# A change to a kernel

A Trainium2 kernel in raw Bass. Each change is traced through the code before it is run; then its result is given, and at the end why.

## The inputs

From the reference program:

~~~python
kernel_name = 'mk_adaln_ffn_d2_seqx_r4_870a35'
~~~

The reference program's inputs, by name, type and shape:

~~~text
x: float32 [4, 512, 512]
fside_BxSxS_0: float32 [4, 512, 512]
cond_512: float32 [4, 128]
L0_cond_w: float32 [512]
L0_cond_u: float32 [512]
L0_ffn_gate_w: float32 [16, 512]
L0_ffn_w1: float32 [16, 352, 512]
L0_ffn_w2: float32 [16, 512, 352]
L0_ffn_w3: float32 [16, 352, 512]
L0_ffn_sw1: float32 [704, 512]
L0_ffn_sw2: float32 [512, 704]
L0_ffn_sw3: float32 [704, 512]
L1_cond_w: float32 [512]
L1_cond_u: float32 [512]
L1_ffn_w1: float32 [2048, 512]
L1_ffn_b1: float32 [2048]
L1_ffn_ln_g: float32 [2048]
L1_ffn_ln_b: float32 [2048]
L1_ffn_w2: float32 [512, 2048]
L1_ffn_b2: float32 [512]
~~~

## The kernel

This version passes the check below. Parts that the changes do not touch are left out, as marked.

~~~python
from contextlib import ExitStack
import concourse.bass as bass
from concourse import mybir
P = 128
F32 = mybir.dt.float32
F32R = mybir.dt.float32r
BF16 = mybir.dt.bfloat16
I32 = mybir.dt.int32
ALU = mybir.AluOpType
ACT = mybir.ActivationFunctionType
AX_X = mybir.AxisListType.X
B, T, C = 4, 512, 512
CK = C // P
TT = T // P
NT = B * TT
E, TOPK = 16, 2
F = 352
FT = 3
SF = 704
SFT = 6
INNER = 2048
IK = INNER // P
NBLK = (B * T * TOPK + E * (P - 1)) // P
# ... lines 24 to 28 left out
def ds(i, n=1):
    return bass.ds(i, n)
def f32(ap):
    return ap.bitcast(F32)
def build(nc, xT, kT, x, cond, wu, gate, sw13, sw2, w13, w2, w1p, w2p, b1, lng, lnb, b2, out,
          xslots, yslots, yshared, upto=5):
    with ExitStack() as ctx:
# ... lines 36 to 38 left out
        def region(nbytes):
            at = top[0]
            top[0] += nbytes + (-nbytes % 32)
            return at
        def at(name, shape, dt, offset):
            return nc.alloc_sbuf_tensor_at(name, shape, dt, offset=offset)
# ... lines 45 to 49 left out
        def place(offset, tensors):
            got = []
            for name, shape, dt in tensors:
                got.append(at(name, shape, dt, offset))
                offset += size(shape, dt) + (-size(shape, dt) % 64)
            return got, offset
# ... lines 56 to 60 left out
        decay = keep("decay", [P, 2, B, CK], F32)
        wu_sb = keep("wu_sb", [P, 4, CK], F32)
        probs = keep("probs", [P, NT, E], F32)
# ... lines 64 to 68 left out
        turn = keep("turn", [1, NBLK + 1], I32)
        unit_out = keep("unit_out", [P, B, CK], F32)
        unit_u = keep("unit_u", [P, B, CK], F32)
        wscale = keep("wscale", [P, 2], F32)
        A = region(2 * 4 * (2 * CK * SF + SFT * C))
        Bx = region(2 * 2 * CK * T * 4)
        Ch = region(2 * SFT * T * 4)
        D = region(NT * C * 4)
        W = region(40960)
        Y = region(2 * C * 4)
        assert top[0] <= nc.sbuf_usable_end, (top[0], nc.sbuf_usable_end)
# ... lines 80 to 95 stand in the diff
        class Sems:
            def __init__(self, ctx_, tag):
                self.ctx, self.tag, self.made = ctx_, tag, {}
            def __getitem__(self, name):
                if name not in self.made:
                    self.made[name] = self.ctx.enter_context(nc.semaphore(f"{self.tag}_{name}"))
                return self.made[name]
        with ExitStack() as st:
            s = Sems(st, "c")
            (cond_sb, ea, tf, dfac, ofac), _ = place(A, [
                ("cond_sb", [P, B], F32), ("ea", [P, 2, CK], F32), ("tf", [P, B], F32), ("dfac", [P, B], F32),
# ... lines 107 to 110 left out
            def _(sp):
                sp.dma_start(cond_sb[:], cond).then_inc(s["small_in"], 16)
                sp.dma_start(wu_sb[:], wu).then_inc(s["small_in"], 16)
# ... lines 114 to 123 left out
            def _(pe):
                pe.wait_ge(s["small_in"], 32)
                pe.wait_ge(s["tables"], 1)
                pe.matmul(ps_c[:, 0:B], ones[:], cond_sb[:], start=True, stop=True).then_inc(s["cond_sum"], 1)
            @block.scalar
            def _(act):
                act.wait_ge(s["small_in"], 32)
                wv = wu_sb[:].rearrange("p (l k) c -> p l k c", k=2)[:, :, 0, :]
                act.activation(ea[:], wv, ACT.Exp).then_inc(s["exp_w"], 1)
                act.wait_ge(s["exp_w"], 1)
                act.activation(ea[:], ea[:], ACT.Exp, scale=-1.0).then_inc(s["exp_w"], 1)
                act.wait_ge(s["cond_sum"], 1)
                act.activation(tf[:], ps_c[:, 0:B], ACT.Exp, scale=-1.0).then_inc(s["exp_s"], 1)
            @block.vector
            def _(dve):
# ... lines 139 to 141 left out
                dve.reciprocal(tf[:], tf[:]).then_inc(s["tf"], 1)
                dve.wait_ge(s["tf"], 2)
                dve.tensor_scalar(dfac[:], tf[:], 0.5, 0.5, ALU.mult, ALU.add).then_inc(s["tf"], 1)
                dve.tensor_scalar(ofac[:], tf[:], 0.2, 0.8, ALU.mult, ALU.add).then_inc(s["tf"], 1)
                dve.wait_ge(s["tf"], 3)
                dve.wait_ge(s["exp_w"], 2)
                for b in range(B):
                    dve.tensor_scalar(decay[:, :, b, :], ea[:], dfac[:, b:b + 1], None, ALU.mult).then_inc(s["decay"], 1)
# ... lines 150 to 200 stand in the diff
                for j in range(2):
                    dve.tensor_tensor_scan(bw[:, j, ::-1], d.to_broadcast([P, T]), ev[:, p, j, ::-1], 0.0,
                                           ALU.mult, ALU.add).then_inc(s["step"], 1)
                dve.wait_ge(s["step"], steps * u + 4)
                dve.scalar_tensor_tensor(out=fw[:, :, 0:T - 1], in0=bw[:, :, 1:T], scalar=d, in1=fw[:, :, 0:T - 1],
                                         op0=ALU.mult, op1=ALU.add).then_inc(s["step"], 1)
                dve.wait_ge(s["uv_ready"], u + 1)
# ... lines 208 to 227 stand in the diff
            return
# ... lines 229 to 236 stand in the diff
                ("s2h", [P, SFT, C], F32R), ("s2l", [P, SFT, C], F32R)])
# ... lines 238 to 248 stand in the diff
            ps_y = st.enter_context(nc.psum_tensor("ps_y", [P, 2, C], F32))
            ps_lg = ps_l[:, 0:TT * E].rearrange("p (t e) -> p t e", e=E)
            block = st.enter_context(nc.Block())
            pieces = [(sw13[w, c], s13h[:, w, c], s13l[:, w, c], P, SF) for w in range(2) for c in range(CK)]
            for f in range(SFT):
                rows = min(P, SF - f * P)
                pieces.append((sw2[f * P:f * P + rows], s2h[0:rows, f], s2l[0:rows, f], rows, C))
# ... lines 256 to 288 stand in the diff
            def _(pool):
# ... lines 290 to 451 stand in the diff
                        r = rows_of(f)
                        hi, lo = hh[0:r, f, t * P:(t + 1) * P], hl[0:r, f, t * P:(t + 1) * P]
                        for i, (l_, r_) in enumerate(((hi, s2h[0:r, f]), (hi, s2l[0:r, f]), (lo, s2h[0:r, f]))):
                            last = pe.matmul(ps_y[:, t % 2], l_, r_, start=(f == 0 and i == 0),
# ... lines 456 to 480 stand in the diff
            s = Sems(st, "r")
            NW = 2 * NPIECE
            (raw,), _ = place(A, [("raw", [P, NW, PIECE], F32)])
            tables, end = place(Ch, [
                ("below", [P, P], BF16), ("ones_b", [P, P], BF16), ("mask", [P, NT, E], BF16),
                ("index16", [P, E], F32), ("full", [P, NT], F32), ("block_no", [1, NBLK + 1], F32),
                ("top", [P, NT], F32), ("cand", [P, NT, E], F32), ("chosen", [P, TOPK, NT, E], F32),
                ("rank", [P, NT, E], F32), ("many", [P, E, NT], F32), ("blocks", [P, E], F32),
                ("ends", [P, E], F32), ("first", [P, E], F32), ("slotf", [P, TOPK, NT], F32),
                ("count", [P, E], F32), ("past", [1, NBLK + 1, E], F32), ("owner", [1, NBLK + 1], F32),
                ("change", [1, NBLK + 1], F32), ("changes", [1, NBLK + 1], F32),
# ... lines 492 to 496 left out
            ps_r = st.enter_context(nc.psum_tensor("ps_r", [P, NT, E], F32))
            ps_n = st.enter_context(nc.psum_tensor("ps_n", [P, 512], F32))
# ... lines 499 to 505 left out
            def _(pool):
# ... lines 507 to 517 left out
                for t in range(NT):
                    for k in range(TOPK):
                        pool.indirect_dma_start(
                            xslots, bass.IndirectOffsetOnAxis(ap=slot[:, k, t:t + 1], axis=0),
                            tok[:, t], None).then_inc(s["scattered"], 16)
                pool.wait_ge(s["scattered"], 16 * NT * TOPK)
            @block.scalar
            def _(act):
                act.wait_ge(s["centred"], 1)
                act.activation(probs[:], probs[:], ACT.Exp).then_inc(s["exped"], 1)
# ... lines 528 to 533 left out
                for m in range(NW):
                    act.wait_ge(s["rounded"], m + 1)
                    wq = (w1q if m < NPIECE else w2q)[:, m % NPIECE]
                    act.activation(wq, raw[:, m], ACT.Copy, bias=-ROUND).then_inc(s["ternary"], 1)
            @block.tensor
            def _(pe):
# ... lines 540 to 542 left out
                for t in range(NT - 1):
                    last = pe.matmul(ps_r[:, t + 1:NT], ones_b[:], mask[:, t].unsqueeze(1).to_broadcast([P, NT - 1 - t, E]),
                                     start=False, stop=t == NT - 2, skip_group_check=True)
                for t in range(NT):
                    last = pe.matmul(ps_n[:, 0:E], ones_b[:], mask[:, t], start=t == 0, stop=t == NT - 1)
# ... lines 548 to 617 left out
        with ExitStack() as st:
# ... lines 619 to 627 left out
            (rawu, rawd, rows_in, hid, gatev, ah, al, bh, bl, ev, uv, fw, bw), end = place(Ch, [
# ... lines 629 to 634 left out
                ("fw1", [P, 2, T], F32), ("bw1", [P, 2, T], F32)])
            assert end <= W, (end, W)
            (k_in,), end = place(W + 32768, [("k_in1", [P, 2, T], F32)])
            assert end <= Y
            ps_x = st.enter_context(nc.psum_tensor("ps_x", [P, CK, P], F32))
            ps_h = st.enter_context(nc.psum_tensor("ps_h", [P, 4, P], F32))
            ps_1 = st.enter_context(nc.psum_tensor("ps_1", [P, 512], F32))
            ps_3 = st.enter_context(nc.psum_tensor("ps_3", [P, 512], F32))
            ps_o = st.enter_context(nc.psum_tensor("ps_o", [P, 2, C], F32))
            block = st.enter_context(nc.Block())
            decay1 = decay[:, 1].rearrange("p b c -> p (b c)")
# ... lines 646 to 652 stand in the diff
            def every_block(eng, body):
                R = 2 * PER
                for i in range(R):
                    body(i, i % 2, i // PER, i % PER)
                with eng.Fori(1, NBLK // R) as j:
                    for i in range(R):
                        body(R * j + i, i % 2, 2 * j + i // PER, i % PER)
                for i in range(R * (NBLK // R), NBLK):
                    body(i, i % 2, i // PER, i % PER)
            def is_first(i):
                return type(i) is int and i == 0
# ... lines 664 to 674 left out
            def _(sp):
                def weights(i, before):
                    e = sp.value_load(block_expert[0:1, ds(i)], min_val=0, max_val=E - 1)
                    for j in range(NU):
                        if not is_first(i):
                            sp.wait_ge(*lo_count(before, j))
                        sp.dma_start(rawu[:, j], w13[ds(e), j].rearrange("a p n -> p (a n)")).then_inc(s[f"wu_in{j}"], 16)
                    for j in range(ND):
                        if not is_first(i):
                            sp.wait_ge(s["pool_lo"], NG * before + NU - NV + j + 1)
                        sp.dma_start(rawd[0:rows(j), j], w2[ds(e), j * P:j * P + rows(j)].rearrange("a p n -> p (a n)")).then_inc(s[f"wd_in{j}"], 16)
# ... lines 686 to 689 left out
            def _(pool):
                def split(i, n):
                    for j in range(NV, NU):
                        pool.wait_ge(s["wu_hi"], NU * n + j + 1)
                        pool.tensor_tensor(buffer(wul, n, j), rawu[:, j], f32(buffer(wuh, n, j)), ALU.subtract).then_inc(s["pool_lo"], 1)
                    for j in range(ND):
                        r = rows(j)
                        pool.wait_ge(s["wd_hi"], ND * n + j + 1)
                        pool.tensor_tensor(buffer(wdl, n, j)[0:r], rawd[0:r, j], f32(buffer(wdh, n, j)[0:r]), ALU.subtract).then_inc(s["pool_lo"], 1)
# ... lines 699 to 702 left out
            def _(act):
                def rows_load(i, p, first):
                    if not first:
                        act.wait_ge(s["x_turned"], i - 1)
                    act.dma_start(rows_in[:, p], xslots[ds(i * P, P)]).then_inc(s[f"rows_in{p}"], 16)
                def k_load(u, p, first):
                    if not first:
                        act.wait_ge(s["uv_ready"], u - 1)
                    act.dma_start(k_in[:, p], k_units[ds(u)].rearrange("a p t -> p (a t)")).then_inc(s[f"k_in{p}"], 16)
# ... lines 712 to 726 left out
                def evict(i, p):
                    act.wait_ge(s["down_done"], i + 2)
                    if type(i) is not int or i >= 2:
                        act.wait_ge(s[f"y_out{p}"], 8 * (i - p))
                    act.activation(y_sb[:, p], ps_o[:, p], ACT.Copy).then_inc(s["y_evicted"], 1)
                    act.wait_ge(s["y_evicted"], i + 1)
                    act.dma_start(yslots[ds(i * P, P)], y_sb[:, p]).then_inc(s[f"y_out{p}"], 16)
# ... lines 734 to 739 left out
                def split_down(i, n):
                    for j in range(ND):
                        r = rows(j)
                        act.wait_ge(s[f"wd_in{j}"], 16 * (n + 1))
                        if j == 0 and not is_first(i):
                            act.wait_ge(s["down_done"], i)
                        act.activation(buffer(wdh, n, j)[0:r], rawd[0:r, j], ACT.Copy).then_inc(s["wd_hi"], 1)
                def body(i, p, u, part):
# ... lines 748 to 760 left out
                    act.wait_ge(s["up_done"], i + 2)
# ... lines 762 to 781 left out
                act.wait_ge(s["y_out0"], 16 * ((NBLK + 1) // 2))
                act.wait_ge(s["y_out1"], 16 * (NBLK // 2))
            @block.vector
            def _(dve):
                def a_lo(i, p):
                    dve.wait_ge(s["a_hi"], i + 1)
                    dve.tensor_tensor(al[:, p], ps_x[:], f32(ah[:, p]), ALU.subtract).then_inc(s["a_lo"], 1)
                def b_lo(i):
                    dve.wait_ge(s["b_hi"], i + 1)
                    dve.tensor_tensor(bl[:], ps_h[:, 0:FT], f32(bh[:]), ALU.subtract).then_inc(s["b_lo"], 1)
                def hidden(i):
                    dve.wait_ge(s["silu"], i + 1)
                    if not is_first(i):
                        dve.wait_ge(s["h_turned"], i)
                    dve.tensor_tensor(hid[:, 0:F], gatev[:], ps_3[:, 0:F], ALU.mult).then_inc(s["hidden"], 1)
                def w_lo(i, n):
                    for j in range(NV):
                        dve.wait_ge(s["wu_hi"], NU * n + j + 1)
# ... lines 800 to 805 stand in the diff
                def scan(u, to, j, back):
                    d = decay1[:, ds(u)].to_broadcast([P, T])
                    o, i_ = (to[:, j, ::-1], ev[:, j, ::-1]) if back else (to[:, j], ev[:, j])
                    dve.tensor_tensor_scan(o, d, i_, 0.0, ALU.mult, ALU.add).then_inc(s["step"], 1)
                def early(u, p, part):
                    if part == 0:
                        dve.wait_ge(s["exped"], 2 * u + 1)
                        dve.tensor_tensor(ev[:, 0], ev[:, 1], k_in[:, p], ALU.mult).then_inc(s["ev_ready"], 1)
                        scan(u, fw, 1, False)
                        dve.wait_ge(s["ev_ready"], u + 1)
                        scan(u, fw, 0, False)
                    if part == 1:
                        scan(u, bw, 0, True)
# ... lines 819 to 827 stand in the diff
                    if part == 1:
                        dve.wait_ge(s["exped"], 2 * u + 2)
                        dve.tensor_tensor(uv[:, 0], uv[:, 1], k_in[:, p], ALU.mult).then_inc(s["uv_ready"], 1)
                        dve.wait_ge(s["uv_ready"], u + 1)
                        dve.wait_ge(s["step"], STEPS * u + 5)
                        dve.tensor_tensor(fw[:], fw[:], uv[:], ALU.add).then_inc(s["step"], 1)
# ... lines 834 to 845 stand in the diff
                        changed = dve.value_load(fresh[0:1, ds(i + 1)], min_val=0, max_val=1)
                        n = dve.value_load(turn[0:1, ds(i + 1)], min_val=0, max_val=E - 1)
                    if not is_first(i):
                        b_lo(i - 1)
                    if not is_last(i):
# ... lines 851 to 853 left out
                    if part == 0 and not is_first(u):
# ... lines 855 to 858 left out
                dve.memset(hid[:, F:FT * P], 0.0).then_inc(s["up_done"], 1)
                dve.memset(hid[:, 0:F], 0.0).then_inc(s["down_done"], 1)
# ... lines 861 to 868 left out
            def _(pe):
                def turn_x(i, p):
# ... lines 871 to 873 left out
                    for c in range(CK):
                        last = pe.transpose(ps_x[:, c], rows_in[:, p, c * P:(c + 1) * P], ident[:])
                    last.then_inc(s["x_turned"], 1)
                def turn_h(i):
                    pe.wait_ge(s["hidden"], i + 1)
                    if not is_first(i):
                        pe.wait_ge(s["b_lo"], i)
                    for f in range(FT):
                        last = pe.transpose(ps_h[:, f], hid[:, f * P:(f + 1) * P], ident[:])
                    last.then_inc(s["h_turned"], 1)
                def up(i, p, n):
                    pe.wait_ge(s["a_lo"], i + 1)
                    for c in range(CK):
                        pe.wait_ge(*lo_count(n, c))
                        for w, ps in enumerate((ps_1, ps_3)):
                            hi, lo = (buffer(v, n, c)[:, w * F:(w + 1) * F] for v in (wuh, wul))
                            for k, (l_, r_) in enumerate(((ah, hi), (ah, lo), (al, hi))):
                                last = pe.matmul(ps[:, 0:F], l_[:, p, c], r_, start=(c == 0 and k == 0),
                                                 stop=(c == CK - 1 and k == 2))
                    last.then_inc(s["up_done"], 1)
                def down(i, p, n):
                    pe.wait_ge(s["b_lo"], i + 1)
                    pe.wait_ge(s["pool_lo"], NG * n + NG)
                    if type(i) is not int or i >= 2:
                        pe.wait_ge(s["y_evicted"], i - 1)
                    for f in range(FT):
                        r = rows(f)
                        hi, lo = (buffer(v, n, f)[0:r] for v in (wdh, wdl))
                        for k, (l_, r_) in enumerate(((bh, hi), (bh, lo), (bl, hi))):
                            last = pe.matmul(ps_o[:, p], l_[0:r, f], r_, start=(f == 0 and k == 0),
                                             stop=(f == FT - 1 and k == 2))
                    last.then_inc(s["down_done"], 1)
# ... lines 906 to 927 left out
        (alpha, quant1, ssq, amax1, half, minus1, consts), _ = place(Y, [
            ("alpha", [P, NT], F32), ("quant1", [P, NT], F32), ("ssq", [P, NT], F32),
            ("amax1", [P, NT], F32), ("half", [P, NT], F32), ("minus1", [P, NT], F32),
            ("consts", [P, 6], F32)])
        with ExitStack() as st:
# ... lines 933 to 938 left out
            ps_r = st.enter_context(nc.psum_tensor("ps_r4", [P, 2, CK, P], F32))
# ... lines 940 to 960 left out
            def _(pe):
                for t in range(NT):
                    wait(pe, s["mixed"], t - 1)
                    for c in range(CK):
                        last = pe.transpose(ps_r[:, t % 2, c], ratio[:, CK * (t // TT) + c, (t % TT) * P:(t % TT + 1) * P], ident[:])
# ... lines 966 to 985 left out
                    dve.tensor_tensor(z1[:, t], sig[:, t % 2], ps_r[:, t % 2].rearrange("p c n -> p (c n)"), ALU.mult).then_inc(s["mixed"], 1)
# ... lines 987 to 1015 left out
        with ExitStack() as st:
# ... lines 1017 to 1028 left out
            ps_q = st.enter_context(nc.psum_tensor("ps_q", [P, CK, P], BF16))
            ps_i = st.enter_context(nc.psum_tensor("ps_i", [P, INNER], F32))
            ps_k = st.enter_context(nc.psum_tensor("ps_k", [P, 2, IK // 2, P], BF16))
            ps_z = st.enter_context(nc.psum_tensor("ps_z", [P, C], F32))
# ... lines 1033 to 1100 left out
            def _(act):
                def step(t, p):
                    if there(t + 1):
                        wait(act, s["xq"], t + 1)
                        act.activation(moved1[:], z1[:, ds(t + 1)].rearrange("p a n -> p (a n)"), ACT.Copy, bias=ROUND,
                                       scale=quant1[:, ds(t + 1)]).then_inc(s["moved1"], 1)
# ... lines 1107 to 1179 left out
            def _(pe):
                def step(t, p):
                    if there(t + 1):
                        pe.wait_ge(s["xq"], t + 2)
                        wait(pe, s["xqT"], t + 1)
                        for c in range(CK):
                            last = pe.transpose(ps_q[:, c], xq[:, c * P:(c + 1) * P], ident_b[:])
# ... lines 1187 to 1189 left out
                        for n in range(INNER // C):
                            for c in range(CK):
                                last = pe.matmul(ps_i[:, n * C:(n + 1) * C], xqT[:, 1 - p, c],
                                                 w1q[:, 2 * c + n // 2, (n % 2) * C:(n % 2 + 1) * C], start=c == 0, stop=c == CK - 1)
                        last.then_inc(s["up_done"], 1)
                    if there(t - 1):
                        pe.wait_ge(s["hq"], t)
                        wait(pe, s["hqT"], t - 1)
                        for k in range(IK):
                            last = pe.transpose(ps_k[:, k // 8, k % 8], hq[:, k * P:(k + 1) * P], ident_b[:])
# ... lines 1200 to 1202 left out
                        for k in range(IK):
                            last = pe.matmul(ps_z[:], hqT[:, k], w2q[:, k // 2, (k % 2) * C:(k % 2 + 1) * C],
# ... lines 1205 to 1243 left out
    args.append(nc.dram_tensor("xslots", (SLOTS, C), F32, kind="Internal").ap())
    args.append(nc.dram_tensor("yslots", (SLOTS, C), F32, kind="Internal").ap())
    args.append(nc.dram_tensor("yshared", (NT, P, C), F32, kind="Internal").ap())
# ... lines 1247 to 1249 left out
~~~

## The check

Each version is built for the chip and then run in the instruction-level simulator with its race detector on. The run must end, and the outputs must be finite and agree with the reference within bounds. A version can fail by a data race, a semaphore race, a deadlock, NaN or inf, wrong values, a read of memory that it has not written, or a refusal by the build. The simulator fills memory that was never written with NaN and refuses most reads of bytes that still belong to an earlier tile.

## Change 1, to the kernel above

~~~diff
--- before.py
+++ after.py
@@ -80,16 +80,6 @@
         ratio = at("ratio", [P, B * CK, T], F32, Bx)
         (w1q, w2q), _ = place(W, [("w1q", [P, NPIECE, PIECE], BF16), ("w2q", [P, NPIECE, PIECE], BF16)])
         y_sb = at("y_sb", [P, 2, C], F32, Y)
-        def wkv_buffers(tag, at_):
-            bufs, _ = place(at_, [
-                (f"k_in{tag}", [P, 2, T], F32),
-                (f"x_in{tag}", [P, 2, T], F32),
-                (f"ev{tag}", [P, 2, 2, T], F32),
-                (f"uv{tag}", [P, 2, 2, T], F32),
-                (f"fw{tag}", [P, 2, T], F32),
-                (f"bw{tag}", [P, 2, T], F32),
-                (f"mixed{tag}", [P, 2, T], F32)])
-            return bufs
         def wait(eng, sem, value):
             if type(value) is not int or value > 0:
                 eng.wait_ge(sem, value)
@@ -150,51 +140,45 @@
                 dve.wait_ge(s["tf"], 4)
                 dve.tensor_copy(unit_out[:], ofac[:].unsqueeze(2).to_broadcast([P, B, CK])).then_inc(s["decay"], 1)
                 dve.tensor_copy(unit_u[:], wu_sb[:, 3].unsqueeze(1).to_broadcast([P, B, CK])).then_inc(s["decay"], 1)
-        def wkv(layer, s, bufs):
+        NUNIT = CK * B
+        def wkv(s, bufs):
             k_in, x_in, ev, uv, fw, bw, mixed = bufs
-            with_x = layer == 0
-            def load(sp, b, c, first):
-                p = c % 2
-                u = CK * b + c
-                if not first:
-                    sp.wait_ge(s["uv_ready"], u - 1)
-                sp.dma_start(k_in[:, p], kT[ds(b), c].rearrange("a p t -> p (a t)")).then_inc(s[f"k_in{p}"], 16)
-                if with_x:
-                    if not first:
-                        sp.wait_ge(s["mixed_ready"], u - 1)
-                    sp.dma_start(x_in[:, p], xT[ds(b), c].rearrange("a p t -> p (a t)")).then_inc(s[f"x_in{p}"], 16)
-            def landed(b, c):
-                return 16 * (2 * b + c // 2 + 1)
-            def prep_dve(dve, b, c):
-                p = c % 2
-                dve.wait_ge(s[f"k_in{p}"], landed(b, c))
+            def load(sp, u):
+                b, c, p = u // CK, u % CK, u % 2
+                wait(sp, s["uv_ready"], u - 1)
+                sp.dma_start(k_in[:, p], kT[b, c]).then_inc(s[f"k_in{p}"], 16)
+                wait(sp, s["mixed_ready"], u - 1)
+                sp.dma_start(x_in[:, p], xT[b, c]).then_inc(s[f"x_in{p}"], 16)
+            def landed(u):
+                return 16 * (u // 2 + 1)
+            def prep_dve(dve, u):
+                p = u % 2
+                dve.wait_ge(s[f"k_in{p}"], landed(u))
                 dve.tensor_scalar(ev[:, p, 1], k_in[:, p], 30.0, None, ALU.min).then_inc(s["k_clipped"], 1)
-                dve.tensor_scalar(uv[:, p, 1], k_in[:, p], wu_sb[:, 2 * layer + 1, c:c + 1], 30.0,
+                dve.tensor_scalar(uv[:, p, 1], k_in[:, p], wu_sb[:, 1, u % CK:u % CK + 1], 30.0,
                                   ALU.add, ALU.min).then_inc(s["uk_clipped"], 1)
-            def prep_act(act, b, c):
-                p, u = c % 2, CK * b + c
+            def prep_act(act, u):
+                p = u % 2
                 act.wait_ge(s["k_clipped"], u + 1)
                 act.activation(ev[:, p, 1], ev[:, p, 1], ACT.Exp).then_inc(s["ek_ready"], 1)
                 act.wait_ge(s["uk_clipped"], u + 1)
                 act.activation(uv[:, p, 1], uv[:, p, 1], ACT.Exp).then_inc(s["eu_ready"], 1)
-                if with_x:
-                    act.wait_ge(s[f"x_in{p}"], landed(b, c))
-                    act.activation(x_in[:, p], x_in[:, p], ACT.Exp, scale=-1.0).then_inc(s["ex"], 1)
-                    act.wait_ge(s["ex"], 2 * u + 1)
-                    act.activation(x_in[:, p], x_in[:, p], ACT.Copy, bias=1.0).then_inc(s["ex"], 1)
-            def prep_pool(pool, b, c):
-                p, u = c % 2, CK * b + c
+                act.wait_ge(s[f"x_in{p}"], landed(u))
+                act.activation(x_in[:, p], x_in[:, p], ACT.Exp, scale=-1.0).then_inc(s["ex"], 1)
+                act.wait_ge(s["ex"], 2 * u + 1)
+                act.activation(x_in[:, p], x_in[:, p], ACT.Copy, bias=1.0).then_inc(s["ex"], 1)
+            def prep_pool(pool, u):
+                p = u % 2
                 pool.wait_ge(s["ek_ready"], u + 1)
                 pool.tensor_tensor(ev[:, p, 0], ev[:, p, 1], k_in[:, p], ALU.mult).then_inc(s["ev_ready"], 1)
                 pool.wait_ge(s["eu_ready"], u + 1)
                 pool.tensor_tensor(uv[:, p, 0], uv[:, p, 1], k_in[:, p], ALU.mult).then_inc(s["uv_ready"], 1)
-            def mix_dve(dve, b, c, first):
-                p, u = c % 2, CK * b + c
-                d = decay[:, layer, ds(b), c]
+            def mix_dve(dve, u):
+                b, c, p = u // CK, u % CK, u % 2
+                d = decay[:, 0, b, c:c + 1]
                 steps = 8
                 dve.wait_ge(s["ev_ready"], u + 1)
-                if not (first and c == 0):
-                    dve.wait_ge(s["mixed_ready"], u)
+                wait(dve, s["mixed_ready"], u)
                 for j in range(2):
                     dve.tensor_tensor_scan(fw[:, j], d.to_broadcast([P, T]), ev[:, p, j], 0.0,
                                            ALU.mult, ALU.add).then_inc(s["step"], 1)
@@ -208,20 +192,15 @@
                 dve.wait_ge(s["step"], steps * u + 5)
                 dve.tensor_tensor(fw[:], fw[:], uv[:, p], ALU.add).then_inc(s["step"], 1)
                 dve.wait_ge(s["step"], steps * u + 6)
-                if with_x:
-                    dve.wait_ge(s["ex"], 2 * u + 2)
-                    dve.scalar_tensor_tensor(out=fw[:, 1], in0=fw[:, 1], scalar=1e-8, in1=x_in[:, p],
-                                             op0=ALU.max, op1=ALU.mult).then_inc(s["step"], 1)
-                else:
-                    dve.tensor_scalar(fw[:, 1], fw[:, 1], 1e-8, None, ALU.max).then_inc(s["step"], 1)
+                dve.wait_ge(s["ex"], 2 * u + 2)
+                dve.scalar_tensor_tensor(out=fw[:, 1], in0=fw[:, 1], scalar=1e-8, in1=x_in[:, p],
+                                         op0=ALU.max, op1=ALU.mult).then_inc(s["step"], 1)
                 dve.wait_ge(s["step"], steps * u + 7)
                 dve.reciprocal(fw[:, 1], fw[:, 1]).then_inc(s["step"], 1)
                 dve.wait_ge(s["step"], steps * u + 8)
-                if not first:
-                    dve.wait_ge(s["mixed_read" if with_x else "turned"], u - 1)
-                    if with_x:
-                        dve.wait_ge(s["x_lo"], u - 1)
-                dve.scalar_tensor_tensor(out=mixed[:, p], in0=fw[:, 0], scalar=unit_out[:, ds(b), c], in1=fw[:, 1],
+                wait(dve, s["mixed_read"], u - 1)
+                wait(dve, s["x_lo"], u - 1)
+                dve.scalar_tensor_tensor(out=mixed[:, p], in0=fw[:, 0], scalar=unit_out[:, b, c:c + 1], in1=fw[:, 1],
                                          op0=ALU.mult, op1=ALU.mult).then_inc(s["mixed_ready"], 1)
             return load, prep_dve, prep_act, prep_pool, mix_dve
         if upto < 1:
@@ -229,8 +208,14 @@
         tok = at("tok", [P, NT, C], F32, D)
         with ExitStack() as st:
             s = Sems(st, "m")
-            bufs = wkv_buffers("0", W)
-            load, prep_dve, prep_act, prep_pool, mix_dve = wkv(0, s, bufs)
+            bufs, _ = place(W, [
+                ("k_in", [P, 2, T], F32), ("x_in", [P, 2, T], F32),
+                ("ev", [P, 2, 2, T], F32),
+                ("uv", [P, 2, 2, T], F32),
+                ("fw", [P, 2, T], F32),
+                ("bw", [P, 2, T], F32),
+                ("mixed", [P, 2, T], F32)])
+            load, prep_dve, prep_act, prep_pool, mix_dve = wkv(s, bufs)
             mixed = bufs[-1]
             (s13h, s13l, s2h, s2l), _ = place(A, [
                 ("s13h", [P, 2, CK, SF], F32R), ("s13l", [P, 2, CK, SF], F32R),
@@ -238,11 +223,12 @@
             (xh, xl), _ = place(Bx, [("xh", [P, 2, CK, T], F32R), ("xl", [P, 2, CK, T], F32R)])
             (hh, hl), _ = place(Ch, [("hh", [P, SFT, T], F32R), ("hl", [P, SFT, T], F32R)])
             stage = at("stage", [P, 4, SF], F32, D + 8 * C * 4)
-            zero = at("zero", [P, C], F32, Ch)
+            zero = at("zero", [P, C], F32, D + (NT - 1) * C * 4)
+            CLEAR = 5
             gate_sb = at("gate_sb", [P, CK, E], F32, top[0])
             hbase = top[0] + CK * E * 4
-            (th, hf), hend = place(hbase, [("th", [P, T], F32), ("hf", [P, T], F32)])
-            assert hend <= nc.sbuf_usable_end, (hend, nc.sbuf_usable_end)
+            hf = at("hf", [P, 2, T], F32, hbase)
+            th = at("th", [P, 2, T], F32, Y)
             ps_t = st.enter_context(nc.psum_tensor("ps_t", [P, TT, P], F32))
             ps_l = st.enter_context(nc.psum_tensor("ps_l", [P, 512], F32))
             ps_u = st.enter_context(nc.psum_tensor("ps_u", [P, 2, 2, T], F32))
@@ -256,33 +242,31 @@
             cut = [0, 4, 8, 12, len(pieces)]
             def rows_of(f):
                 return min(P, SF - f * P)
+            def tiles_of(b, c):
+                return (2 * c, 2 * c + 1) if b and 2 * c < SFT else ()
             @block.sync
             def _(sp):
                 sp.dma_start(gate_sb[:], gate).then_inc(s["gate_in"], 16)
-                load(sp, 0, 0, True)
-                load(sp, 0, 1, True)
+                load(sp, 0)
+                load(sp, 1)
                 for n, (src, _, _, rows, cols) in enumerate(pieces):
                     if n >= 4:
                         sp.wait_ge(s["piece_lo"], n - 3)
                     sp.dma_start(stage[0:rows, n % 4, 0:cols], src).then_inc(s[f"piece_in{n % 4}"], 16)
-                    if n == 5:
-                        load(sp, 0, 2, False)
-                    if n == 9:
-                        load(sp, 0, 3, False)
-                def store(b, t):
-                    y = TT * b + t
-                    sp.wait_ge(s["y_evicted"], y + 1)
-                    sp.dma_start(yshared[ds(y)].rearrange("a p n -> p (a n)"), y_sb[:, t % 2]).then_inc(s[f"y_out{t % 2}"], 16)
+                    if n in (3, 7, 11):
+                        load(sp, n // 4 + 2)
                 sp.wait_ge(s["zero"], 1)
-                sp.dma_start(xslots.rearrange("(n p) c -> p n c", p=P),
-                             zero[:].unsqueeze(1).to_broadcast([P, NBLK, C])).then_inc(s["cleared"], 16)
-                with sp.Fori(1, B) as b:
-                    for c in range(CK):
-                        load(sp, b, c, False)
+                for b in range(1, B + 1):
+                    for u in range(5 if b == 1 else CK * b + 3, min(CK * (b + 1) + 3, NUNIT)):
+                        load(sp, u)
+                        n = min(CLEAR, NBLK - CLEAR * (u - 5))
+                        if n > 0:
+                            sp.dma_start(xslots.rearrange("(n p) c -> p n c", p=P)[:, CLEAR * (u - 5):CLEAR * (u - 5) + n],
+                                         zero[:].unsqueeze(1).to_broadcast([P, n, C])).then_inc(s["cleared"], 16)
                     for t in range(TT):
-                        store(b - 1, t)
-                for t in range(TT):
-                    store(B - 1, t)
+                        y = TT * (b - 1) + t
+                        sp.wait_ge(s["y_evicted"], y + 1)
+                        sp.dma_start(yshared[y], y_sb[:, t % 2]).then_inc(s[f"y_out{t % 2}"], 16)
                 for p in range(2):
                     sp.wait_ge(s[f"y_out{p}"], 16 * NT // 2)
             @block.gpsimd
@@ -290,162 +274,134 @@
                 def x_lo(b, c):
                     u = CK * b + c
                     pool.wait_ge(s["x_hi"], u + 1)
-                    pool.tensor_tensor(xl[:, ds(b % 2), c].rearrange("p a t -> p (a t)"), mixed[:, c % 2],
-                                       f32(xh[:, ds(b % 2), c].rearrange("p a t -> p (a t)")), ALU.subtract).then_inc(s["x_lo"], 1)
+                    pool.tensor_tensor(xl[:, b % 2, c], mixed[:, c % 2], f32(xh[:, b % 2, c]), ALU.subtract).then_inc(s["x_lo"], 1)
                 def h_lo(b, f):
                     n = SFT * b + f
                     r = rows_of(f)
                     pool.wait_ge(s["h_hi"], n + 1)
-                    pool.tensor_tensor(hl[0:r, f], hf[0:r], f32(hh[0:r, f]), ALU.subtract).then_inc(s["h_lo"], 1)
+                    pool.tensor_tensor(hl[0:r, f], hf[0:r, f % 2], f32(hh[0:r, f]), ALU.subtract).then_inc(s["h_lo"], 1)
                 pool.memset(zero[:], 0.0).then_inc(s["zero"], 1)
-                prep_pool(pool, 0, 0)
-                for c in range(CK):
-                    if c + 1 < CK:
-                        prep_pool(pool, 0, c + 1)
-                    for n in range(cut[c], cut[c + 1]):
-                        _, hi, lo, rows, cols = pieces[n]
-                        pool.wait_ge(s["piece_hi"], n + 1)
-                        pool.tensor_tensor(lo, stage[0:rows, n % 4, 0:cols], f32(hi), ALU.subtract).then_inc(s["piece_lo"], 1)
-                    x_lo(0, c)
-                with pool.Fori(1, B) as b:
-                    prep_pool(pool, b, 0)
+                prep_pool(pool, 0)
+                prep_pool(pool, 1)
+                for b in range(B + 1):
                     for c in range(CK):
-                        if c + 1 < CK:
-                            prep_pool(pool, b, c + 1)
-                        if c > 0:
-                            h_lo(b - 1, 2 * c - 2)
-                            h_lo(b - 1, 2 * c - 1)
-                        x_lo(b, c)
-                for f in range(SFT):
-                    h_lo(B - 1, f)
+                        if b < B:
+                            x_lo(b, c)
+                        if CK * b + c + 2 < NUNIT:
+                            prep_pool(pool, CK * b + c + 2)
+                        for n in range(cut[c], cut[c + 1]) if b == 0 else ():
+                            _, hi, lo, rows, cols = pieces[n]
+                            pool.wait_ge(s["piece_hi"], n + 1)
+                            pool.tensor_tensor(lo, stage[0:rows, n % 4, 0:cols], f32(hi), ALU.subtract).then_inc(s["piece_lo"], 1)
+                        for f in tiles_of(b, c):
+                            h_lo(b - 1, f)
             @block.scalar
             def _(act):
-                def x_hi(b, c, first):
+                def x_hi(b, c):
                     u = CK * b + c
                     act.wait_ge(s["mixed_ready"], u + 1)
-                    if not first:
-                        act.wait_ge(s["up_done"], SFT * (b - 1))
-                    act.activation(xh[:, ds(b % 2), c].rearrange("p a t -> p (a t)"), mixed[:, c % 2], ACT.Copy).then_inc(s["x_hi"], 1)
+                    wait(act, s["up_done"], SFT * (b - 1))
+                    act.activation(xh[:, b % 2, c], mixed[:, c % 2], ACT.Copy).then_inc(s["x_hi"], 1)
                     act.wait_ge(s["turned"], u + 1)
-                    act.activation(tok[:, ds(TT * b, TT), c * P:(c + 1) * P], ps_t[:], ACT.Copy).then_inc(s["tok_ready"], 1)
-                def hidden(b, f, first):
+                    if b == B - 1 and c == 0:
+                        act.wait_ge(s["cleared"], 16 * -(-NBLK // CLEAR))
+                    act.activation(tok[:, TT * b:TT * (b + 1), c * P:(c + 1) * P], ps_t[:], ACT.Copy).then_inc(s["tok_ready"], 1)
+                def tanh(b, f):
                     n = SFT * b + f
                     r = rows_of(f)
                     act.wait_ge(s["up_done"], n + 1)
-                    act.activation(th[0:r], ps_u[0:r, f % 2, 0], ACT.Tanh, scale=0.5).then_inc(s["tanh"], 1)
+                    if f < 2:
+                        wait(act, s[f"y_out{f}"], 16 * 2 * b)
+                    act.activation(th[0:r, f % 2], ps_u[0:r, f % 2, 0], ACT.Tanh, scale=0.5).then_inc(s["tanh"], 1)
+                def h_hi(b, f):
+                    n = SFT * b + f
+                    r = rows_of(f)
                     act.wait_ge(s["hidden"], n + 1)
-                    if not first:
-                        act.wait_ge(s["down_done"], TT * b)
-                    act.activation(hh[0:r, f], hf[0:r], ACT.Copy).then_inc(s["h_hi"], 1)
-                def evict(b, t, first):
+                    wait(act, s["down_done"], TT * b)
+                    act.activation(hh[0:r, f], hf[0:r, f % 2], ACT.Copy).then_inc(s["h_hi"], 1)
+                def evict(b, t):
                     y = TT * b + t
                     act.wait_ge(s["down_done"], y + 1)
-                    if not first:
-                        act.wait_ge(s[f"y_out{t % 2}"], 16 * (2 * b + t // 2))
+                    wait(act, s[f"y_out{t % 2}"], 16 * (2 * b + t // 2))
                     act.activation(y_sb[:, t % 2], ps_y[:, t % 2], ACT.Copy).then_inc(s["y_evicted"], 1)
-                prep_act(act, 0, 0)
-                for c in range(CK):
-                    if c + 1 < CK:
-                        prep_act(act, 0, c + 1)
-                    for n in range(cut[c], cut[c + 1]):
-                        _, hi, _, rows, cols = pieces[n]
-                        act.wait_ge(s[f"piece_in{n % 4}"], 16 * (n // 4 + 1))
-                        act.activation(hi, stage[0:rows, n % 4, 0:cols], ACT.Copy).then_inc(s["piece_hi"], 1)
-                    x_hi(0, c, True)
-                def batch(b, first):
-                    prep_act(act, b, 0)
+                prep_act(act, 0)
+                prep_act(act, 1)
+                for b in range(B + 1):
                     for c in range(CK):
-                        if c + 1 < CK:
-                            prep_act(act, b, c + 1)
-                        if c > 0:
-                            hidden(b - 1, 2 * c - 2, first)
-                            hidden(b - 1, 2 * c - 1, first)
-                        x_hi(b, c, first)
-                    for t in range(TT):
-                        evict(b - 1, t, first and t < 2)
-                act.wait_ge(s["cleared"], 16)
-                batch(1, True)
-                with act.Fori(2, B) as b:
-                    batch(b, False)
-                for f in range(SFT):
-                    hidden(B - 1, f, False)
-                for t in range(TT):
-                    evict(B - 1, t, False)
+                        if b < B:
+                            x_hi(b, c)
+                        if CK * b + c + 2 < NUNIT:
+                            prep_act(act, CK * b + c + 2)
+                        for n in range(cut[c], cut[c + 1]) if b == 0 else ():
+                            _, hi, _, rows, cols = pieces[n]
+                            act.wait_ge(s[f"piece_in{n % 4}"], 16 * (n // 4 + 1))
+                            act.activation(hi, stage[0:rows, n % 4, 0:cols], ACT.Copy).then_inc(s["piece_hi"], 1)
+                        for f in tiles_of(b, c):
+                            tanh(b - 1, f)
+                        for f in tiles_of(b, c):
+                            h_hi(b - 1, f)
+                        if b and c == CK - 1:
+                            for t in range(TT):
+                                evict(b - 1, t)
             @block.vector
             def _(dve):
-                def hidden(b, f, first):
+                def hidden(b, f):
                     n = SFT * b + f
                     r = rows_of(f)
                     dve.wait_ge(s["tanh"], n + 1)
-                    dve.scalar_tensor_tensor(out=th[0:r], in0=th[0:r], scalar=1.0, in1=ps_u[0:r, f % 2, 0],
+                    dve.scalar_tensor_tensor(out=th[0:r, f % 2], in0=th[0:r, f % 2], scalar=1.0, in1=ps_u[0:r, f % 2, 0],
                                              op0=ALU.add, op1=ALU.mult).then_inc(s["silu"], 1)
                     dve.wait_ge(s["silu"], n + 1)
-                    if not first:
-                        dve.wait_ge(s["h_lo"], n)
-                    dve.scalar_tensor_tensor(out=hf[0:r], in0=th[0:r], scalar=0.5, in1=ps_u[0:r, f % 2, 1],
+                    wait(dve, s["h_lo"], n - 1)
+                    dve.scalar_tensor_tensor(out=hf[0:r, f % 2], in0=th[0:r, f % 2], scalar=0.5, in1=ps_u[0:r, f % 2, 1],
                                              op0=ALU.mult, op1=ALU.mult).then_inc(s["hidden"], 1)
-                def logits(b):
-                    dve.wait_ge(s["mixed_read"], CK * (b + 1))
-                    dve.tensor_copy(probs[:, ds(TT * b, TT), :], ps_lg).then_inc(s["logits_read"], 1)
-                prep_dve(dve, 0, 0)
-                for c in range(CK):
-                    if c + 1 < CK:
-                        prep_dve(dve, 0, c + 1)
-                    mix_dve(dve, 0, c, c < 2)
-                logits(0)
-                def batch(b, first):
-                    prep_dve(dve, b, 0)
+                prep_dve(dve, 0)
+                prep_dve(dve, 1)
+                mix_dve(dve, 0)
+                for b in range(B + 1):
                     for c in range(CK):
-                        if c + 1 < CK:
-                            prep_dve(dve, b, c + 1)
-                        if c > 0:
-                            hidden(b - 1, 2 * c - 2, first and c == 1)
-                            hidden(b - 1, 2 * c - 1, False)
-                        mix_dve(dve, b, c, False)
-                    logits(b)
-                batch(1, True)
-                with dve.Fori(2, B) as b:
-                    batch(b, False)
-                for f in range(SFT):
-                    hidden(B - 1, f, False)
+                        u = CK * b + c
+                        if u + 2 < NUNIT:
+                            prep_dve(dve, u + 2)
+                        if u + 1 < NUNIT:
+                            mix_dve(dve, u + 1)
+                        for f in tiles_of(b, c):
+                            hidden(b - 1, f)
+                        if c == CK - 1 and b < B:
+                            dve.wait_ge(s["mixed_read"], u + 1)
+                            dve.tensor_copy(probs[:, TT * b:TT * (b + 1), :], ps_lg).then_inc(s["logits_read"], 1)
             @block.tensor
             def _(pe):
-                def turn(b, c, first_unit, first_batch):
+                def turn(b, c):
                     u = CK * b + c
                     m = mixed[:, c % 2]
                     pe.wait_ge(s["mixed_ready"], u + 1)
-                    if not first_unit:
-                        pe.wait_ge(s["tok_ready"], u)
+                    wait(pe, s["tok_ready"], u)
                     for t in range(TT):
                         last = pe.transpose(ps_t[:, t], m[:, t * P:(t + 1) * P], ident[:])
                     last.then_inc(s["turned"], 1)
-                    if c == 0 and not first_batch:
-                        pe.wait_ge(s["logits_read"], b)
+                    if c == 0:
+                        wait(pe, s["logits_read"], b)
                     for t in range(TT):
                         last = pe.matmul(ps_lg[:, t], m[:, t * P:(t + 1) * P], gate_sb[:, c], start=(c == 0 and t == 0),
                                          stop=(c == CK - 1 and t == TT - 1), skip_group_check=True)
-                        if t == TT - 1:
-                            last.then_inc(s["mixed_read"], 1)
-                def up(b, f, first):
+                    last.then_inc(s["mixed_read"], 1)
+                def up(b, f):
                     n = SFT * b + f
                     r = rows_of(f)
-                    if f % 2 == 0 and not first:
-                        pe.wait_ge(s["hidden"], n)
+                    wait(pe, s["hidden"], n - 1)
                     if f == 0:
                         pe.wait_ge(s["x_lo"], CK * (b + 1))
                     for w in range(2):
                         for c in range(CK):
                             hi, lo = s13h[:, w, c, f * P:f * P + r], s13l[:, w, c, f * P:f * P + r]
-                            rh = xh[:, ds(b % 2), c].rearrange("p a t -> p (a t)")
-                            rl = xl[:, ds(b % 2), c].rearrange("p a t -> p (a t)")
-                            for i, (l_, r_) in enumerate(((hi, rh), (hi, rl), (lo, rh))):
-                                last = pe.matmul(ps_u[0:r, f % 2, w], l_, r_, start=(c == 0 and i == 0),
+                            for i, (l_, r_) in enumerate(((hi, xh), (hi, xl), (lo, xh))):
+                                last = pe.matmul(ps_u[0:r, f % 2, w], l_, r_[:, b % 2, c], start=(c == 0 and i == 0),
                                                  stop=(c == CK - 1 and i == 2))
                     last.then_inc(s["up_done"], 1)
-                def down(b, t, first):
+                def down(b, t):
                     y = TT * b + t
-                    if not first:
-                        pe.wait_ge(s["y_evicted"], y - 1)
+                    wait(pe, s["y_evicted"], y - 1)
                     if t == 0:
                         pe.wait_ge(s["h_lo"], SFT * (b + 1))
                     for f in range(SFT):
@@ -456,25 +412,17 @@
                                              stop=(f == SFT - 1 and i == 2))
                     last.then_inc(s["down_done"], 1)
                 pe.wait_ge(s["gate_in"], 16)
-                for c in range(CK):
-                    turn(0, c, c == 0, True)
-                pe.wait_ge(s["piece_lo"], len(pieces))
-                def batch(b, first):
+                for b in range(B + 1):
                     for c in range(CK):
-                        turn(b, c, False, False)
-                        if c < CK - 1:
-                            up(b - 1, 2 * c, first and c == 0)
-                            up(b - 1, 2 * c + 1, first and c == 0)
-                        else:
+                        if b < B:
+                            turn(b, c)
+                        if b == 1 and c == 0:
+                            pe.wait_ge(s["piece_lo"], len(pieces))
+                        for f in tiles_of(b, c):
+                            up(b - 1, f)
+                        if b and c == CK - 1:
                             for t in range(TT):
-                                down(b - 1, t, first and t < 2)
-                batch(1, True)
-                with pe.Fori(2, B) as b:
-                    batch(b, False)
-                for f in range(SFT):
-                    up(B - 1, f, False)
-                for t in range(TT):
-                    down(B - 1, t, False)
+                                down(b - 1, t)
         if upto < 2:
             return
         with ExitStack() as st:
@@ -646,7 +594,6 @@
             out1 = unit_out[:].rearrange("p b c -> p (b c)")
             u1 = unit_u[:].rearrange("p b c -> p (b c)")
             k_units = kT.rearrange("b c p t -> (b c) p t")
-            NUNIT = B * CK
             assert PER * NUNIT >= NBLK > PER * (NUNIT - 1)
             def rows(j):
                 return min(P, F - j * P)
@@ -800,6 +747,8 @@
                         dve.tensor_tensor(buffer(wul, n, j), rawu[:, j], f32(buffer(wuh, n, j)), ALU.subtract).then_inc(s["vec_lo"], 1)
                 STEPS = 8
                 def clip(u, p):
+                    if not is_first(u):
+                        dve.wait_ge(s["step"], STEPS * (u - 1) + 6)
                     dve.wait_ge(s[f"k_in{p}"], 8 * (u - p) + 16)
                     dve.tensor_scalar(ev[:, 1], k_in[:, p], 30.0, None, ALU.min).then_inc(s["clipped"], 1)
                     dve.tensor_scalar(uv[:, 1], k_in[:, p], u1[:, ds(u)], 30.0, ALU.add, ALU.min).then_inc(s["clipped"], 1)
@@ -819,9 +768,8 @@
                         dve.wait_ge(s["step"], STEPS * u + 4)
                         dve.scalar_tensor_tensor(out=fw[:, :, 0:T - 1], in0=bw[:, :, 1:T], scalar=decay1[:, ds(u)],
                                                  in1=fw[:, :, 0:T - 1], op0=ALU.mult, op1=ALU.add).then_inc(s["step"], 1)
-                    if part == 2:
-                        dve.wait_ge(s["step"], STEPS * u + 7)
-                        dve.reciprocal(fw[:, 1], fw[:, 1]).then_inc(s["step"], 1)
+                    if part == 2 and (type(u) is not int or u < NUNIT - 1):
+                        clip(u + 1, 1 - p)
                 def late(u, p, part):
                     if part == 0:
                         scan(u, bw, 1, True)
@@ -834,12 +782,12 @@
                         dve.wait_ge(s["step"], STEPS * u + 6)
                         dve.tensor_scalar(fw[:, 1], fw[:, 1], 1e-8, None, ALU.max).then_inc(s["step"], 1)
                     if part == 2:
+                        dve.wait_ge(s["step"], STEPS * u + 7)
+                        dve.reciprocal(fw[:, 1], fw[:, 1]).then_inc(s["step"], 1)
                         dve.wait_ge(s["step"], STEPS * u + 8)
                         dve.scalar_tensor_tensor(out=ratio[:, ds(u)].rearrange("p a t -> p (a t)"), in0=fw[:, 0],
                                                  scalar=out1[:, ds(u)], in1=fw[:, 1],
                                                  op0=ALU.mult, op1=ALU.mult).then_inc(s["ratio"], 1)
-                        if type(u) is not int or u < NUNIT - 1:
-                            clip(u + 1, 1 - p)
                 def body(i, p, u, part):
                     pu = (p - part) % 2
                     if not is_last(i):
~~~

### Trace

1. The diff, in its order.
   - `wkv_buffers` goes; the same list, minus the tag, is placed at W in block "m".
   - `wkv` loses `layer` and `first`. It takes u, with p = u % 2, and `wait` skips values of 0 or less.
   - `zero` moves from Ch to D + 15·2048. `hf` becomes [P,2,T] at hbase, and `th` becomes [P,2,T] at Y, over `y_sb`.
   - SP: loads run further ahead and the single xslots clear becomes several of 5 blocks, all unrolled.
   - Pool, ACT, DVE and PE: loops over b in 0..4 and c in 0..3. Preparation runs two units ahead and the mix one ahead. `tanh` and `h_hi` are split.
   - `NUNIT` is defined earlier.
   - Expert block: `clip(u+1)` moves from late part 2 to early part 2 with a new `step` wait. The reciprocal moves from early part 2 to late part 2.

2. Space. W holds 4096+4096+8192+8192+3·4096 = 36864 bytes, within 40960. `hf` is 4096 bytes where `th` and `hf` together were 4096. `th` is 4096, exactly region Y. `stage` covers D+16384 to D+27648 and `zero` covers D+30720 to D+32768, so they are disjoint inside D.

3. Clearing. NBLK = 6128//128 = 47, and CLEAR = 5 needs ten DMAs. SP at b=1 runs u=5..10 and at b=2 u=11..14. At u=14, n = min(5, 2) = 2, and at u=15 n is negative. The total is 160, equal to `16 * -(-NBLK // CLEAR)`. Does `tok` overwrite `zero` too soon? Tile 15 is written only for b=3, and ACT waits for 160 at c=0 before it. Only the full total is awaited, so partial counts from several DMAs in flight do no harm.

4. Can that wait deadlock? The tenth clear follows `load(14)`, which needs `mixed_ready` 13 and `uv_ready` 13. `mix_dve(12)` is at DVE step 11, `prep_act(12)` at ACT step 10 and `prep_pool(12)` at Pool step 10. ACT blocks only at step 12. SP reaches the b=2 loads after stores y=0..3, which need ACT step 7 evictions. Those need h_lo 6 and turned 8, neither of which needs load 11. The path is open.

5. Start-up. SP issues loads 0 and 1, pieces 0..3, then `load(2)`, which needs `mixed_ready` 1 from `mix_dve(0)`. Units 0 and 1 are prepared before the loops. ACT does x_hi(0), prep_act(2), pieces 0..3. Piece 7 needs piece_lo 4, which Pool gives in c=0, and then comes load(3). Piece 11 needs 8, and then load(4), required by ACT in c=2 before pieces 8..11. Piece 13 needs 10, and load(5) follows before ACT's pieces 12 and 13. No cycle forms.

6. Later batches. `load(15)` is in SP's b=3, after stores 4..7 from ACT step 11, and ACT needs it at step 13. Eviction y=6 waits for store y=4. That store stands behind load(14), which needs DVE step 11, ACT step 10 and Pool step 10. At b=4, `range(19, 16)` is empty and stores 12..15 follow. The final 128 on each `y_out` is eight stores.

7. Input and pair buffers. `load(u)` overwrites `k_in[p]` after `uv_ready` u-1, meaning Pool finished u-2. Pool itself waited for both clips, so the DVE reads are done. `x_in[p]` waits for mixed u-1. `prep_dve(u+2)` overwrites `ev[:, p, 1]` and `uv[:, p, 1]` after `mix_dve(u)`, which waited for ev_ready, uv_ready and step 8u+6. Pool writes `ev[:, p, 0]` after `ek_ready` u+3, which follows the same clip. `mixed[p]` waits for mixed_read and x_lo at u-1, and x_lo follows x_hi. All closed.

8. `th` over `y_sb`. C = T = 512, so the halves coincide. `tanh(b, 0)` waits for y_out0 ≥ 32b, exactly two stores per parity per earlier batch. For f=2, ACT has passed `h_hi` of f=0 and f=1, so DVE has finished reading `th`. Eviction comes after `h_hi(b, 5)` waited for hidden 6b+6. Can two stores of one parity share a semaphore in flight? Eviction y+2 waits for store y in full, so no.

9. `hf` and PSUM. `hidden` for n waits for h_lo n-1, the reader of the same half at n-2. `up` waits for hidden n-1, the last reader of ps_u half n-2. tanh(1) reads half 1 while DVE works on half 0, in other banks. Tanh of tile 2 follows hidden ≥ 2. The Trainium skill's PSUM page requires guarding by bank, and each half and w is one 2 KiB bank. ps_t, ps_l, ps_u and ps_y use 1+1+4+2 = 8 banks.

10. `xh` and `hh`. x_hi(b) waits for up_done 6(b-1), so batch b-2 is finished. Batch b-1 uses the other half. h_hi waits for down_done 4b. `up` waits for x_lo 4(b+1), and piece_lo 14 precedes the first `up`. turn(b,0) waits for logits_read b, and DVE gives it after mixed_read 4b. DVE's preceding mix_dve(4b) needs only mixed_read 4b-1. Closed.

11. Expert-block steps. PER = 3. Steps 1 and 2 are forward scans, 3 and 4 backward scans, 5 the shifted sum, 6 adding `uv`, 7 the max; all are issued by the end of part 1. `clip(u+1)` waits for 8u+6, so the last readers of `ev` and `uv` have finished. In late part 2 the reciprocal waits for 8u+7 and gives 8u+8, and the ratio waits for it. The count stays 8.

12. Does `early(u+1)` overwrite `fw` while the ratio reads it? Formerly the clip came after the ratio and its Exp gated the scans. Now the clip no longer covers that. The ratio is still ahead on the same VectorE queue, which the Trainium skill's TensorE page calls strict FIFO for VectorE. That is issue order, and the VectorE page denies safety only for a read after a write. The lines under `if part == 0 and not is_first(u):`, where a wait on `ratio` could stand, are left out. This remains a small open risk.

13. `clip(u+1, 1-p)` needs its `k_in` load in the same part-2 body as before, only earlier. `k_load(u+1)` itself waits for uv_ready u, already given by unit u-1. Where ACT issues it is left out. Unit 15 has blocks 45 and 46 only, and its part 2 finish is in left-out lines. The former reciprocal and ratio needed both helpers there, and early part 2 at u=15 now does nothing.

14. The riskiest printed accesses are `tok` over `zero`, closed by the `cleared` wait of 160, and `th` over `y_sb`, closed by the `y_out` wait of 32b. The remaining risk is an unordered `fw` overwrite or a late `k_in` load in unseen lines. No printed line leads to a failure, so the forecast is a pass.

Verdict before the run: it passes the check (chance of passing: 84 in 100).

### Result

The version passed the check.

## Why change 1 passed

A near version deadlocked:

~~~text
DeadlockException: Deadlock detected!
simulate(): machine quiescent with 31 timeline(s) still parked — deadlock:
  core 0 I-1034: parked on SemWait { wait: SyncWait { sync_type: semaphore, id: 109, ant_name: Some("m_k_in0"), wait_mode: sem_ge_imm, wait_value: Some(80), wait_reg: None }, receive_overhead_ns: 7 }
  core 0 I-1567: parked on SemWait { wait: SyncWait { sync_type: semaphore, id: 110, ant_name: Some("m_mixed_ready"), wait_mode: sem_ge_imm, wait_value: Some(8), wait_reg: None }, receive_overhead_ns: 12 }
[cut]
~~~

From that version to this one:

~~~diff
--- before.py
+++ after.py
@@ -224,5 +224,6 @@
             (hh, hl), _ = place(Ch, [("hh", [P, SFT, T], F32R), ("hl", [P, SFT, T], F32R)])
             stage = at("stage", [P, 4, SF], F32, D + 8 * C * 4)
-            zero = at("zero", [P, C], F32, Ch)
+            zero = at("zero", [P, C], F32, D + (NT - 1) * C * 4)
+            CLEAR = 5
             gate_sb = at("gate_sb", [P, CK, E], F32, top[0])
             hbase = top[0] + CK * E * 4
@@ -256,9 +257,11 @@
                         load(sp, n // 4 + 2)
                 sp.wait_ge(s["zero"], 1)
-                sp.dma_start(xslots.rearrange("(n p) c -> p n c", p=P),
-                             zero[:].unsqueeze(1).to_broadcast([P, NBLK, C])).then_inc(s["cleared"], 16)
                 for b in range(1, B + 1):
-                    for u in range(max(CK * b, 5), min(CK * (b + 1), NUNIT)):
+                    for u in range(5 if b == 1 else CK * b + 3, min(CK * (b + 1) + 3, NUNIT)):
                         load(sp, u)
+                        n = min(CLEAR, NBLK - CLEAR * (u - 5))
+                        if n > 0:
+                            sp.dma_start(xslots.rearrange("(n p) c -> p n c", p=P)[:, CLEAR * (u - 5):CLEAR * (u - 5) + n],
+                                         zero[:].unsqueeze(1).to_broadcast([P, n, C])).then_inc(s["cleared"], 16)
                     for t in range(TT):
                         y = TT * (b - 1) + t
@@ -301,4 +304,6 @@
                     act.activation(xh[:, b % 2, c], mixed[:, c % 2], ACT.Copy).then_inc(s["x_hi"], 1)
                     act.wait_ge(s["turned"], u + 1)
+                    if b == B - 1 and c == 0:
+                        act.wait_ge(s["cleared"], 16 * -(-NBLK // CLEAR))
                     act.activation(tok[:, TT * b:TT * (b + 1), c * P:(c + 1) * P], ps_t[:], ACT.Copy).then_inc(s["tok_ready"], 1)
                 def tanh(b, f):
@@ -332,6 +337,4 @@
                             act.wait_ge(s[f"piece_in{n % 4}"], 16 * (n // 4 + 1))
                             act.activation(hi, stage[0:rows, n % 4, 0:cols], ACT.Copy).then_inc(s["piece_hi"], 1)
-                        if b == 1 and c == 0:
-                            act.wait_ge(s["cleared"], 16)
                         for f in tiles_of(b, c):
                             tanh(b - 1, f)
~~~

The place most likely to break is SP's order of loads and stores. A store `y` waits for `y_evicted`, given by `evict` at ACT b=1, c=3. Before that, ACT runs `prep_act(8)` at c=2 and `prep_act(9)` at c=3, so loads 8 and 9 must not stand behind stores 0 to 3.

`range(5 if b == 1 else CK * b + 3, min(CK * (b + 1) + 3, NUNIT))` gives 5 to 10 at b=1, so both are issued first. Load 10 waits for `mixed_ready` 9, from `mix_dve(8)` at DVE b=1, c=3, which needs no store. Loads 11 to 14 and then 15 follow in the same way.

The near version's `range(max(CK * b, 5), min(CK * (b + 1), NUNIT))` stops at 7. Load 8 stood behind store 0. `landed(8)` is 16·5 = 80, exactly the parked wait on `m_k_in0`: DVE stops in `prep_dve(8)`, just before `mix_dve(7)`. The wait on `m_mixed_ready` 8 is then likely PE's `turn(1, 3)`; the message names no engine. ACT waits for `k_clipped` 9 and never evicts, so the cycle closes.

The deciding rule comes from the code: a wait on SP's queue holds every later load. On a chip the near version would likely hang too; not run.

The trace in hindsight. The forecast was right. Step 4 decided it: stores 0 to 3 need ACT's step 7, and "neither of which needs load 11". It left unsaid that ACT passes `prep_act(8)` and `prep_act(9)` first, which need loads 8 and 9; the new range issues those before the stores. Step 6 closes the same question for loads 14 and 15. Step 14 ranked two memory overlaps as riskiest and omitted this ordering, where the near version failed. Steps 12 and 13 rested on left-out lines. The pass settles for the checker that `fw` is not overwritten in a race and that `k_in` arrives; it settles neither for the chip.

To carry over. When preparation is moved further ahead of its consumer, check that the queue issuing the loads places each one before any store whose eviction stands behind that preparation on another engine.
